# A change to a kernel

A Trainium2 kernel in raw Bass. Each change is traced through the code before it is run; then its result is given, and at the end why.

## The inputs

From the reference program:

~~~python
kernel_name = 'mk_seq_postln_d1_jaxref_r4_3487b8'
~~~

The reference program's inputs, by name, type and shape:

~~~text
L0_attn_x: float32 [8, 512, 256]
L0_attn_c_attn_w: float32 [768, 256]
L0_attn_c_attn_b: float32 [768]
L0_attn_q2l_w: float32 [32, 16]
L0_attn_q2l_b: float32 [32]
L0_attn_kv2l_w: float32 [32, 16]
L0_attn_kv2l_b: float32 [32]
L0_attn_l2o_w: float32 [16, 32]
L0_attn_l2o_b: float32 [16]
L0_attn_wqk_w: float32 [32, 32]
L0_attn_wqk_b: float32 [32]
L0_attn_cproj_w: float32 [256, 256]
L0_attn_cproj_b: float32 [256]
L0_ffn_norm_g: float32 [256]
L0_ffn_norm_b: float32 [256]
L0_ffn_slot_g: float32 [256]
L0_ffn_slot_b: float32 [256]
L0_ffn_scale: float32 [1]
L0_ffn_slot_embeds: float32 [16, 64, 256]
L0_ffn_Wg: float32 [16, 256, 512]
L0_ffn_bg: float32 [16, 512]
L0_ffn_Wu: float32 [16, 256, 512]
L0_ffn_bu: float32 [16, 512]
L0_ffn_Wd: float32 [16, 512, 256]
L0_ffn_bd: float32 [16, 256]
~~~

## The kernel

This version passes the check below. Parts that the changes do not touch are left out, as marked.

~~~python
import concourse.bass as bass
from concourse import mybir
B, T, C = 8, 512, 256
H, HD, L = 16, 16, 32
E, S, F, DO = 16, 64, 512, 256
P = 128
GH = P // L
G = H // GH
NT = T // P
NC = C // P
NS = E * S // P
NF = F // P
# ... lines 13 to 21 left out
QUAD = 4
GROUP_SLOTS = 8
SPAN = G * GROUP_SLOTS
MAX_UNITS = ((0, 0, 4), (1, 0, 4), (2, 0, 2), (2, 2, 2), (3, 0, 2), (3, 2, 2))
EXP_UNITS = ((0, 0, 2), (0, 2, 2), (1, 0, 2), (1, 2, 2), (2, 0, 4), (3, 0, 4))
# ... lines 27 to 31 left out
POOL_AT = {"sin": -27.31, "add": -23.69, "klo": -21.17, "mask": 1.94, "bias": 41.5}
SP_AT = {"xt": -66.0, "x": 31.25, "stack": -19.9, "store": 89.0}
def order(at, front=(), last=(), join=()):
    todo = []
    def add(slot, step):
        todo.append((slot + at[step[0]], len(todo), step))
    for b in range(B):
        for name in at:
            if name in ("lat", "wqk", "neg", "yT", "khi", "qhi", "y", "shuffle", "cos", "qlo", "negmax", "sin", "add", "klo", "stack", "place"):
                for g in range(G):
                    add(SPAN * b + GROUP_SLOTS * g, (name, b, g))
            elif name in ("max", "exp"):
                for g in range(G):
                    for u in range(len(MAX_UNITS)):
                        add(SPAN * b + GROUP_SLOTS * g + UNIT_SLOTS * u, (name, b, g, u))
            elif name in ("pv", "mask"):
                for g in range(G):
                    for j in range(NT):
                        add(SPAN * b + GROUP_SLOTS * g + UNIT_SLOTS * EXP_LAST[j], (name, b, g, j))
            elif name in ("seT", "seh", "sel"):
                for c in range(NC if b == 0 else 0):
                    add(0, (name, b, c))
            elif name not in ("wv", "wlat", "blat", "kvrows", "slotg", "senorm", "sestat", "sescale") or b == 0:
                add(SPAN * b, (name, b))
    attention = [step for _, _, step in sorted(todo)]
    steps, n = [], 0
    for w in range(-2, B):
        for name, ahead, *more in (last if w == B - 1 else front):
            b = ahead if name == "weight" else w + ahead
            if 0 <= b < B:
                left = join[n] if n < len(join) else 0
                while len(attention) > left:
                    steps.append(attention.pop(0))
                steps.append((name, b, *more))
                n += 1
    return steps + attention
def fills(steps):
    free, left = list(range(RING)), [0] * QUAD
    slot_of, turn_of = {}, {}
    last = max(n for n, s in enumerate(steps) if s[0] in MISC_STEPS + ("pv",))
    for n, s in enumerate(steps):
        if n == last:
            free.insert(0, RING)
        if s[0] in PAIR_STEPS:
            r = free.pop(0)
            free.append(r)
# ... lines 78 to 105 stand in the diff
    ALU, ACT, AX = mybir.AluOpType, mybir.ActivationFunctionType, mybir.AxisListType
    pe_steps = order(PE_AT, PE_FRONT, PE_LAST, PE_JOIN)
    slot_of, turn_of, FILLS = fills(pe_steps)
# ... lines 109 to 111 left out
    c2_dram = nc.dram_tensor("c2_dram", (B, P, NS * T), f32).ap()
    sl_dram = nc.dram_tensor("sl_dram", (E, P, NC, B, S), f32).ap()
    KB = 1024
    at = [(nc.sbuf_base + 63) // 64 * 64]
    def place(name, shape, dt, offset=None):
        size = 2 if dt == bf16 else 4
        for n in shape[1:]:
            size *= n
        size = (size + 31) // 32 * 32
        base = at[0] if offset is None else offset
        if offset is None:
            at[0] += size
        assert base + size <= nc.sbuf_usable_end, (name, base + size)
        return nc.alloc_sbuf_tensor_at(name, shape, dt, offset=base)
    ident = place("ident", [P, P], f32)
    rowsum_r = place("rowsum_r", [P, B, NT], f32)
    const_end = at[0]
    ng = place("ng", [P, NC], f32)
    nb_ = place("nb_", [P, NC], f32)
# ... lines 131 to 141 left out
    lat = place("lat", [P, 2, T], f32)
# ... lines 143 to 166 left out
    blat = place("blat", [P, 2, G], f32)
    cpb = place("cpb", [P, C], f32)
    negmax_at = at[0]
    negmax = place("negmax", [P, G, 2, GH, NT], f32)
    zeros = place("zeros", [P, GH, NT], f32)
    mx = place("mx", [P, G, GH, NT], f32)
# ... lines 173 to 177 left out
    sg = place("sg", [P, NC], f32)
    sb_ = place("sb_", [P, NC], f32)
    ss = place("ss", [P, 1], f32)
# ... lines 181 to 189 stand in the diff
    kvr = place("kvr", [L, P], f32)
    l2r = place("l2r", [L, P], f32)
    l2b = place("l2b", [1, P], f32)
# ... lines 193 to 201 left out
    se = place("se", [P, NS, C], f32, temp_at + 18 * KB)
    seT = place("seT", [P, NC, E * S], f32, temp_at + 26 * KB)
    at[0] = attn_at
    z = [place(f"z{i + 1}", [P, NT, C], f32) for i in range(2)]
    zh = [place(f"zh{i}", [P, NT, C], f32r) for i in range(2)]
    zl = [place(f"zl{i}", [P, NT, C], f32r) for i in range(2)]
    xn = place("xn", [P, NC, T], f32)
    xnh = place("xnh", [P, NC, T], f32r)
    xnl = place("xnl", [P, NC, T], f32r)
    s1s, c1, dh, dl = [], [], [], []
# ... lines 212 to 220 left out
    e2 = [place(f"e2{i}", [P, 2, T], f32) for i in range(4)]
# ... lines 222 to 225 left out
    sls = [place(f"sls{i}", [P, NC, 512], f32) for i in range(2)]
# ... lines 227 to 262 left out
    c2 = [place(f"c2{i}", [P, NS, T], f32, raw_at[i]) for i in range(2)]
# ... lines 264 to 270 left out
    ring = [nc.alloc_psum_tensor(f"ring{r}", [P, 2, 512], f32) for r in range(RING)]
    tail = nc.alloc_psum_tensor("tail", [P, 2, 512], f32)
    misc, ybank = tail[:, 0, :], tail[:, 1, :]
    pairs = ring + [tail]
    sem = nc.alloc_semaphore
# ... lines 276 to 280 left out
    pair_filled = [sem(f"pair_filled{r}") for r in range(QUAD)]
    pair_drained = [sem(f"pair_drained{r}") for r in range(QUAD)]
    misc_filled, misc_drained = sem("misc_filled"), sem("misc_drained")
    y_filled, y_drained = sem("y_filled"), sem("y_drained")
# ... lines 285 to 288 left out
    stacked = [sem(f"stacked{g}") for g in range(G)]
    max_placed = [sem(f"max_placed{g}") for g in range(G)]
    neg_ready = sem("neg_ready")
    masked = sem("masked")
    ln_ready, applied = sem("ln_ready"), sem("applied")
    x1_stored, z_stored = sem("x1_stored"), sem("z_stored")
# ... lines 295 to 302 stand in the diff
    bias_loaded = [sem(f"bias_loaded{i}") for i in range(2)]
    w_high, w_low, w_low_pool = sem("w_high"), sem("w_low"), sem("w_low_pool")
    gated, hid_high, hid_low = sem("gated"), sem("hid_high"), sem("hid_low")
    down_filled, down_drained = sem("down_filled"), sem("down_drained")
    eo_placed = [sem(f"eo_placed{i}") for i in range(2)]
    c2_loaded = [[sem(f"c2_loaded{i}_{k}") for k in range(NS // 2)] for i in range(2)]
# ... lines 309 to 313 left out
    def slot(step):
        return slot_of[step]
    def fill_count(step, done=1):
        return turn_of[step] + done
    def misc_count(step, done=1):
        return misc_no[step] + done
    def last_read(engine, g):
        read = ("exp", B - 1, g, len(EXP_UNITS) - 1)
        engine.wait_ge(pair_filled[slot(read)], fill_count(read))
    def group(b, g, done=1):
        return b * G + g + done
    def bcast(ap, shape):
        return ap.to_broadcast(shape)
# ... lines 327 to 344 left out
    def gu_count(p, i, f, done=1):
# ... lines 346 to 352 left out
        nc.tensor.matmul(dst, lh, rh, start=first, stop=False)
        nc.tensor.matmul(dst, ll, rh, start=False, stop=False)
        return nc.tensor.matmul(dst, lh, rl, start=False, stop=last)
    def fp(ap):
        return ap.bitcast(f32)
# ... lines 358 to 365 left out
    with nc.Block() as block:
        @block.sync
        def _(sp):
# ... lines 369 to 389 left out
            def load_weight(p, i, k):
                e = 2 * p + i
                dst, src = (
# ... lines 393 to 402 left out
            for st in order(SP_AT, SP_FRONT, SP_LAST, SP_JOIN):
# ... lines 404 to 413 left out
                elif name == "stack":
                    g, src = st[2], stg[st[2] % 2]
                    sp.wait_ge(misc_drained, misc_count(("wqk", b, g)))
                    sp.wait_ge(k_low, group(b, g))
                    if b:
                        done = ("exp", b - 1, g, len(EXP_UNITS) - 1)
# ... lines 420 to 424 left out
                    )):
                        for h in range(GH):
                            rows = slice(h * L, (h + 1) * L)
# ... lines 428 to 432 left out
                elif name == "z":
                    if b < 2:
                        for read in (("lat", B - 1, G - 1), ("v", B - 1)):
                            sp.wait_ge(pair_filled[slot(read)], fill_count(read))
                        load_z(b)
                    else:
                        sp.wait_ge(pair_filled[slot(("zT", b - 2))], fill_count(("zT", b - 2)))
                        sp.wait_ge(z_low, b - 1)
# ... lines 441 to 447 left out
                elif name == "c2":
                    n = st[2]
                    sp.wait_ge(pair_drained[slot(st)], fill_count(st))
                    sp.dma_start(c2_dram[b, :, 2 * n * T:2 * (n + 1) * T], c2s[n][:, :, :]).then_inc(c2_stored[n], 16)
                elif name == "weight":
                    if st == ("weight", 0, 1):
                        read = ("s1", B - 1, NT - 1)
# ... lines 455 to 462 stand in the diff
                    sp.wait_ge(pair_drained[slot(st)], fill_count(st))
                    for d in range(NC):
                        dst = sl_dram[h * (E // 2):(h + 1) * (E // 2), :, d, b, :].rearrange("e p s -> p e s")
                        sp.dma_start(dst, sls[h][:, d, :].rearrange("p (e s) -> p e s", s=S)).then_inc(sl_stored[h], 16)
# ... lines 467 to 483 left out
            sp.wait_ge(sl_stored[1], B * NC * 16)
# ... lines 485 to 539 left out
        def _(pool):
            nc.gpsimd.memset(ident[:, :], 0.0).then_inc(pool_ready, 1)
# ... lines 542 to 546 left out
            for m in (ident, identb):
# ... lines 548 to 554 left out
            nc.gpsimd.memset(fp(qks[KS_ROWS:KS_ROWS + 2, :, 1, :, :]), 1.0).then_inc(pool_ready, 1)
            pool.wait_ge(pool_ready, POOL_SETUP)
            pool.wait_ge(setup_dve, GBD_DVE)
            g3 = gbd[:, :].rearrange("p (h o) -> p h o", o=HD)
            nc.gpsimd.affine_select(out=g3, in_=g3, compare_op=ALU.is_ge, fill=0.0, base=0,
                                    pattern=[[-HD, P // HD], [0, HD]], channel_multiplier=1).then_inc(gbd_masked, 1)
            pool.wait_ge(gbd_masked, 1)
# ... lines 562 to 568 stand in the diff
                    pool.wait_ge(shuffled, group(b, g))
                    nc.gpsimd.tensor_tensor(out=rot[:, :, :], in0=rot[:, :, :], in1=sin2, op=ALU.mult).then_inc(sined, 1)
                elif name == "add":
                    g = st[2]
                    pool.wait_ge(sined, group(b, g))
                    pool.wait_ge(cosed, group(b, g))
                    nc.gpsimd.tensor_tensor(out=rope[:, :, :], in0=rope[:, :, :], in1=rot[:, :, :], op=ALU.add).then_inc(roped, 1)
                elif name == "klo":
                    g = st[2]
                    pool.wait_ge(k_high, group(b, g))
                    nc.gpsimd.tensor_tensor(out=stg[g % 2][:, 3, :], in0=rope[:, 1, :], in1=fp(stg[g % 2][:, 2, :]),
                                            op=ALU.subtract).then_inc(k_low, 1)
                elif name == "mask":
                    g, j = st[2:]
                    for u, unit in enumerate(EXP_UNITS):
                        if unit[0] == j:
                            done = ("exp", b, g, u)
                            pool.wait_ge(pair_drained[slot(done)], fill_count(done))
                    m = pt[j % 2][:, :, 0:P]
                    nc.gpsimd.affine_select(out=m, in_=m, compare_op=ALU.is_ge, fill=0.0, base=0,
                                            pattern=[[0, GH], [1, P]], channel_multiplier=-1).then_inc(masked, 1)
                elif name == "bias":
                    if b == 0:
                        pool.wait_ge(in_tail, IN_TAIL * 16)
# ... lines 593 to 602 stand in the diff
                nc.gpsimd.tensor_tensor(out=wul[i][:, :, :], in0=wu[i][:, :, :], in1=fp(wuh[i][:, :, :]), op=ALU.subtract).then_inc(w_low_pool, 1)
            def expert(p, i, more):
                if more:
                    split_low(p + i, 1 - i)
                for f in range(NF):
                    n = (2 * p + i) * NF + f
                    pool.wait_ge(hid_high, n + 1)
                    nc.gpsimd.tensor_tensor(out=hl[:, f, :], in0=hid[f % 2][:, :], in1=fp(hh[:, f, :]), op=ALU.subtract).then_inc(hid_low, 1)
# ... lines 611 to 618 left out
        def _(act):
# ... lines 620 to 624 left out
            ):
                act.dma_start(dst, src).then_inc(landed, 16)
# ... lines 627 to 631 left out
            for st in order(ACT_AT, ACT_FRONT, ACT_LAST, ACT_JOIN):
                name, b = st[:2]
                if st in slot_of:
                    tile = pairs[slot(st)]
                    full, empty = pair_filled[slot(st)], pair_drained[slot(st)]
# ... lines 637 to 649 left out
                elif name == "wlat":
                    for w in range(2):
                        act.wait_ge(lat_made, w + 1)
                        for odd in range(2):
                            src = ring[1 + w][:, odd, :].rearrange("p (c m l) -> p c m l", c=NC, m=NC)
# ... lines 655 to 661 left out
                elif name == "seT":
                    c = st[2]
                    act.wait_ge(full, fill_count(st))
                    nc.scalar.activation(seT[:, c, :].rearrange("p (k s) -> p k s", k=2), tile[:, :, :], ACT.Identity,
                                         bias=sb_[:, c:c + 1], scale=sg[:, c:c + 1]).then_inc(empty, 1)
                elif name == "seh":
                    c = st[2]
                    done = ("seT", b, c)
# ... lines 670 to 682 left out
                elif name == "neg":
# ... lines 684 to 687 left out
                    if b:
                        done = ("exp", b - 1, g, len(EXP_UNITS) - 1)
# ... lines 690 to 697 left out
                elif name == "y":
                    g = st[2]
                    act.wait_ge(y_filled, group(b, g))
                    if group(b, g, 0):
                        read = ("yT", b, g - 1) if g else ("yT", b - 1, G - 1)
                        act.wait_ge(misc_filled, misc_count(read))
                    nc.scalar.activation(ys[:, :], ybank[:, :], ACT.Copy).then_inc(y_drained, 1)
                elif name == "yTT":
                    act.wait_ge(full, fill_count(st))
                    if b:
                        read = ("cproj", b - 1)
                        act.wait_ge(pair_filled[slot(read)], fill_count(read))
                    nc.scalar.activation(yT_[:, :, :], tile[:, :, :], ACT.Copy).then_inc(empty, 1)
                elif name == "apply":
                    act.wait_ge(ln_ready, b + 1)
                    act.wait_ge(x1_stored, b * 16)
                    for w, dst in enumerate((x1, x[b % 2])):
                        for t in range(NT):
                            last = nc.scalar.activation(dst[:, t, :], x[b % 2][:, t, :], ACT.Identity, bias=nmean[:, w, t:t + 1], scale=ny[:, w, t:t + 1])
                    last.then_inc(applied, 1)
                elif name == "xn":
                    act.wait_ge(pair_drained[slot(("zT", b))], fill_count(("zT", b)))
                    if b:
                        for t in range(NT):
                            read = ("s1", b - 1, t)
                            act.wait_ge(pair_filled[slot(read)], fill_count(read))
                    nc.scalar.activation(xnh[:, :, :], xn[:, :, :], ACT.Copy).then_inc(xn_high, 1)
                elif name == "zh":
                    act.wait_ge(z_loaded[b % 2], (b // 2 + 1) * 16)
                    if b >= 2:
                        read = ("slots", b - 2, 1)
                        act.wait_ge(pair_filled[slot(read)], fill_count(read))
                    nc.scalar.activation(zh[b % 2][:, :, :], z[b % 2][:, :, :], ACT.Copy).then_inc(z_high, 1)
                elif name == "s1":
                    n = st[2]
                    act.wait_ge(s1_max, b * NT + n + 1)
                    if (b, n) == (0, 0):
                        act.wait_ge(cosed, B * G)
                        act.wait_ge(roped, B * G)
                        act.wait_ge(k_low, B * G)
                        act.wait_ge(misc_filled, misc_count(("wqk", B - 1, G - 1)))
                        for g in range(G):
                            act.wait_ge(stacked[g], B * 3 * GH * 16)
# ... lines 741 to 771 stand in the diff
                    act.wait_ge(c2_stored[n], b * 16)
                    if b == 0 and n < 2:
                        last_read(act, 0)
                    elif b == 0:
                        act.wait_ge(y_filled, B * G)
# ... lines 777 to 782 stand in the diff
                if f == 0:
                    act.wait_ge(bias_loaded[i], (p + 1) * 32)
                nc.scalar.activation(gate[f % 2][:, :], ring[gu_slot(i, f)][:, 0, :], ACT.Gelu, bias=bias_e[i][:, f:f + 1]).then_inc(gated, 1)
            def hid_split(p, i, f):
# ... lines 787 to 789 left out
                nc.scalar.activation(hh[:, f, :], hid[f % 2][:, :], ACT.Copy).then_inc(hid_high, 1)
# ... lines 791 to 829 left out
        def _(dve):
# ... lines 831 to 848 left out
            def blink(ins):
                chain[0] += 1
                ins.then_inc(dve_chain, 1)
                dve.wait_ge(dve_chain, chain[0])
# ... lines 853 to 859 left out
            for st in order(DVE_AT, DVE_FRONT, DVE_LAST, DVE_JOIN):
# ... lines 861 to 924 left out
                elif name == "shuffle":
                    g = st[2]
                    src = ("lat", b, g)
# ... lines 928 to 930 left out
                elif name == "cos":
                    g, src = st[2], ("lat", b, st[2])
                    dve.wait_ge(pair_drained[slot(src)], fill_count(src))
                    dve.wait_ge(k_low, group(b, g, 0))
                    if group(b, g, 0):
                        read = ("wqk", b, g - 1) if g else ("wqk", b - 1, G - 1)
# ... lines 937 to 949 left out
                elif name == "negmax":
                    g = st[2]
                    for r in range(QUAD):
                        done = [fill_count(s) for s in (("max", b, g, u) for u in range(len(MAX_UNITS))) if slot(s) == r]
# ... lines 954 to 959 left out
                elif name == "yT":
                    g = st[2]
                    dve.wait_ge(misc_filled, misc_count(st))
                    if b and g == 0:
                        read = ("yTT", b - 1)
# ... lines 965 to 974 left out
                elif name == "ln":
                    src = ("cproj", b)
                    dve.wait_ge(pair_drained[slot(src)], fill_count(src))
# ... lines 978 to 985 left out
                    blink(nc.vector.tensor_scalar(out=nv[:, 1, :], in0=meanvar[:, 0:NT, 1], scalar1=1.0 + EPS, scalar2=EPS * EPS,
                                                  op0=ALU.mult, op1=ALU.add))
                    rsqrt_of(blink, nv[:, :, :], ny[:, :, :], nt_[:, :, :])
                    nc.vector.scalar_tensor_tensor(out=nmean[:, :, :], in0=bcast(meanvar[:, 0:NT, 0].unsqueeze(1), [P, 2, NT]), scalar=-1.0,
                                                   in1=ny[:, :, :], op0=ALU.mult, op1=ALU.mult).then_inc(ln_ready, 1)
                elif name == "zT":
                    dve.wait_ge(full, fill_count(st))
# ... lines 993 to 995 left out
                    for c in range(NC):
                        last = nc.vector.tensor_scalar(out=xn[:, c, :], in0=tile[:, c, :], scalar1=ng[:, c:c + 1], scalar2=nb_[:, c:c + 1],
                                                       op0=ALU.mult, op1=ALU.add)
                    last.then_inc(empty, 1)
                elif name == "xn":
                    dve.wait_ge(xn_high, b + 1)
                    nc.vector.tensor_tensor(out=xnl[:, :, :], in0=xn[:, :, :], in1=fp(xnh[:, :, :]), op=ALU.subtract).then_inc(xn_low, 1)
                elif name == "s1":
# ... lines 1004 to 1040 stand in the diff
                    dve.wait_ge(sl_stored[h], b * NC * 16)
# ... lines 1042 to 1050 stand in the diff
            assert chain[0] == CHAIN, chain[0]
            def hidden(p, i, f):
                n = (2 * p + i) * NF
                dve.wait_ge(gated, n + f + 1)
                dve.wait_ge(hid_low, n + max(f - 1, 0))
                nc.vector.scalar_tensor_tensor(out=hid[f % 2][:, :], in0=ring[gu_slot(i, f)][:, 1, :], scalar=bias_e[i][:, NF + f:NF + f + 1],
                                               in1=gate[f % 2][:, :], op0=ALU.add, op1=ALU.mult).then_inc(gu_drained[gu_slot(i, f)], 1)
            def drain_down(p, i, tile=tail):
                dve.wait_ge(down_filled, 2 * p + i + 1)
                dve.wait_ge(eo_placed[i], p * 32)
                for m in range(2):
                    last = nc.vector.tensor_tensor(out=est[i][:, 2 * m:2 * m + 2, :], in0=tile[:, m, :].rearrange("p (q o) -> p q o", q=2),
                                                   in1=bcast(bdb[i][:, :].unsqueeze(1), [P, 2, DO]), op=ALU.add)
# ... lines 1064 to 1123 left out
        def _(pe):
            pe.wait_ge(in_lat, IN_LAT * 16)
            nc.tensor.matmul(ring[0][:, 0, 0:P], kvr[:, :], l2r[:, :], start=True, stop=True).then_inc(gbd_made, 1)
            for w in range(2):
                for g in range(G):
                    rows, m = slice(g % 2 * 64, g % 2 * 64 + 64), 2 * w + g // 2
                    for c in range(NC):
                        dst = ring[1 + w][:, g % 2, (c * NC + g // 2) * P:(c * NC + g // 2 + 1) * P]
# ... lines 1132 to 1139 left out
            for st in pe_steps:
# ... lines 1141 to 1245 left out
                elif name == "cproj":
                    src = ("yTT", b)
                    pe.wait_ge(pair_drained[slot(src)], fill_count(src))
# ... lines 1249 to 1254 left out
                    last.then_inc(full, 1)
                elif name == "zT":
                    pe.wait_ge(z_loaded[b % 2], (b // 2 + 1) * 16)
                    for c in range(NC):
                        for t in range(NT):
                            last = nc.tensor.transpose(tile[:, c, t * P:(t + 1) * P], z[b % 2][:, t, c * P:(c + 1) * P], ident[:, :])
                    last.then_inc(full, 1)
                elif name == "s1":
# ... lines 1263 to 1267 left out
                    rows = slice(t * P, (t + 1) * P)
                    for k in range(2):
                        cols = slice(k * 512, (k + 1) * 512)
# ... lines 1271 to 1292 stand in the diff
                    if n == 0:
                        for t in range(NT):
                            src = ("s1", b, t)
                            pe.wait_ge(pair_drained[slot(src)], fill_count(src))
                    for k in range(2):
                        for t in range(NT):
                            last = nc.tensor.transpose(tile[:, k, t * P:(t + 1) * P], c1[b % 2][:, t, (2 * n + k) * P:(2 * n + k + 1) * P], ident[:, :])
# ... lines 1300 to 1308 stand in the diff
                        for t in range(NT):
                            last = mm3(tile[:, d, :], zh[b % 2][:, t, d * P:(d + 1) * P], zl[b % 2][:, t, d * P:(d + 1) * P], dh[h][:, t, :], dl[h][:, t, :],
                                       t == 0, t == NT - 1)
                    last.then_inc(full, 1)
            def gate_up(p, i, f):
                r = gu_slot(i, f)
                pe.wait_ge(gu_drained[r], gu_count(p, i, f, 0))
                if first(p) and i * NF + f < RING:
                    pe.wait_ge(pair_drained[r], FILLS[r])
# ... lines 1318 to 1320 left out
                cols = slice(f * P, (f + 1) * P)
                for k, (wh, wlo) in enumerate(((wgh[i], wgl[i]), (wuh[i], wul[i]))):
                    for c in range(NC):
                        last = mm3(ring[r][:, k, :], wh[:, c, cols], wlo[:, c, cols], slh[i][:, c, :], sll[i][:, c, :], c == 0, c == NC - 1)
                last.then_inc(gu_filled[r], 1)
            def down_step(p, i, tile=tail):
# ... lines 1327 to 1330 left out
                if first(p) and i == 0:
                    pe.wait_ge(pair_drained[RING], FILLS[RING])
                for m in range(B // 2):
                    rows = slice(m * P, (m + 1) * P)
# ... lines 1335 to 1423 left out
~~~

## The check

Each version is built for the chip and then run in the instruction-level simulator with its race detector on. The run must end, and the outputs must be finite and agree with the reference within bounds. A version can fail by a data race, a semaphore race, a deadlock, NaN or inf, wrong values, a read of memory that it has not written, or a refusal by the build. The simulator fills memory that was never written with NaN and refuses most reads of bytes that still belong to an earlier tile.

## Change 1, to the kernel above

~~~diff
--- before.py
+++ after.py
@@ -78,28 +78,29 @@
             slot_of[s], turn_of[s] = r, left[r]
             left[r] += 1
     return slot_of, turn_of, left
-PE_FRONT = (("zT", 1), ("c2", 0, 0), ("c2", 0, 1), ("s2", 0, 0), ("s2", 0, 1), ("s2", 0, 2), ("slots", -1, 1), ("d", 0, 0),
-            ("s2", 0, 3), ("d", 0, 1), ("s1", 1, 0), ("d", 0, 2), ("s1", 1, 1), ("s1", 1, 2), ("d", 0, 3), ("s1", 1, 3),
-            ("slots", 0, 0), ("c2", 0, 2), ("c2", 0, 3))
-ACT_FRONT = (("c2", 0, 0), ("c2", 0, 1), ("xn", 1), ("s2", 0, 0), ("s2", 0, 1), ("s2", 0, 2), ("zh", 1), ("d", 0, 0), ("d", 0, 1),
-             ("s2", 0, 3), ("d", 0, 2), ("s1", 1, 0), ("s1", 1, 1), ("d", 0, 3), ("s1", 1, 2), ("s1", 1, 3), ("c2", 0, 2), ("c2", 0, 3))
-DVE_FRONT = (("zT", 1), ("s2", 0, 0), ("s2", 0, 1), ("s2", 0, 2), ("e2", 0, 0), ("xn", 1), ("e2", 0, 1), ("e2", 0, 2), ("slots", -1, 1),
-             ("s2", 0, 3), ("d", 0, 0), ("d", 0, 1), ("e2", 0, 3), ("s1", 1, 0), ("d", 0, 2), ("s1", 1, 1), ("s1", 1, 2), ("d", 0, 3),
-             ("s1", 1, 3), ("slots", 0, 0), ("rows", 1))
+PE_FRONT = (("topT", 0), ("zT", 1), ("c2", 0, 0), ("c2", 0, 1), ("topB", 0), ("sumT", -1, 1), ("slots", -1, 1), ("sumB", -1, 1),
+            ("c2", 0, 2), ("c2", 0, 3), ("s1", 1, 0), ("s1", 1, 1), ("s1", 1, 2), ("s1", 1, 3), ("sumT", 0, 0), ("slots", 0, 0), ("sumB", 0, 0))
+ACT_FRONT = (("c2", 0, 0), ("c2", 0, 1), ("xn", 1), ("e", 0, 0), ("e", 0, 1), ("sumB", -1, 1), ("c2", 0, 2), ("c2", 0, 3), ("e", 0, 2),
+             ("s1", 1, 0), ("e", 0, 3), ("s1", 1, 1), ("zh", 1), ("s1", 1, 2), ("s1", 1, 3), ("sumB", 0, 0))
+DVE_FRONT = (("topT", 0), ("zT", 1), ("sub", 0, 0), ("sub", 0, 1), ("xn", 1), ("sub", 0, 2), ("sub", 0, 3), ("sumT", -1, 1),
+             ("slots", -1, 1), ("s1", 1, 0), ("s1", 1, 1), ("s1", 1, 2), ("sumT", 0, 0), ("s1", 1, 3), ("slots", 0, 0), ("rows", 1))
+POOL_FRONT = (("lo", 0, 0), ("lo", 0, 1), ("sum", 0, 0), ("lo", 0, 2), ("lo", 0, 3), ("sum", 0, 1), ("zl", 1))
 SP_FRONT = (("c2", 0, 0), ("c2", 0, 1), ("slots", -1, 1), ("z", 2), ("slots", 0, 0), ("c2", 0, 2), ("c2", 0, 3))
-PE_LAST = (("s2", 0, 0), ("s2", 0, 1), ("s2", 0, 2), ("slots", -1, 1), ("d", 0, 0), ("s2", 0, 3), ("d", 0, 1), ("d", 0, 2), ("slots", 0, 0),
-           ("d", 0, 3), ("c2", 0, 0), ("c2", 0, 1), ("c2", 0, 2), ("c2", 0, 3), ("slots", 0, 1))
-ACT_LAST = (("s2", 0, 0), ("s2", 0, 1), ("s2", 0, 2), ("d", 0, 0), ("s2", 0, 3), ("d", 0, 1), ("d", 0, 2), ("weight", 0, 1), ("d", 0, 3),
-            ("weight", 0, 2), ("weight", 0, 3), ("c2", 0, 0), ("c2", 0, 1), ("c2", 0, 2), ("c2", 0, 3), ("weight", 0, 0))
-DVE_LAST = (("s2", 0, 0), ("s2", 0, 1), ("s2", 0, 2), ("e2", 0, 0), ("e2", 0, 1), ("slots", -1, 1), ("s2", 0, 3), ("d", 0, 0), ("e2", 0, 2),
-            ("d", 0, 1), ("e2", 0, 3), ("d", 0, 2), ("slots", 0, 0), ("d", 0, 3), ("weight", 0, 1), ("weight", 0, 3), ("weight", 0, 0), ("slots", 0, 1))
+PE_LAST = (("topT", 0), ("c2", 0, 0), ("c2", 0, 1), ("topB", 0), ("sumT", -1, 1), ("slots", -1, 1), ("sumB", -1, 1), ("c2", 0, 2), ("c2", 0, 3),
+           ("sumT", 0, 0), ("slots", 0, 0), ("sumB", 0, 0), ("sumT", 0, 1), ("slots", 0, 1), ("sumB", 0, 1))
+ACT_LAST = (("c2", 0, 0), ("c2", 0, 1), ("e", 0, 0), ("e", 0, 1), ("sumB", -1, 1), ("e", 0, 2), ("c2", 0, 2), ("c2", 0, 3), ("e", 0, 3),
+            ("weight", 0, 1), ("sumB", 0, 0), ("weight", 0, 2), ("weight", 0, 3), ("sumB", 0, 1), ("weight", 0, 0))
+DVE_LAST = (("topT", 0), ("sub", 0, 0), ("sub", 0, 1), ("sub", 0, 2), ("sub", 0, 3), ("sumT", -1, 1), ("slots", -1, 1),
+            ("sumT", 0, 0), ("weight", 0, 1), ("slots", 0, 0), ("sumT", 0, 1), ("weight", 0, 3), ("weight", 0, 0), ("slots", 0, 1))
+POOL_LAST = (("lo", 0, 0), ("lo", 0, 1), ("sum", 0, 0), ("lo", 0, 2), ("lo", 0, 3), ("sum", 0, 1))
 SP_LAST = (("weight", 0, 1), ("weight", 0, 2), ("weight", 0, 3), ("slots", -1, 1), ("slots", 0, 0), ("weight", 0, 0), ("weight", 1, 0),
            ("c2", 0, 0), ("c2", 0, 1), ("c2", 0, 2), ("c2", 0, 3), ("slots", 0, 1))
-PE_JOIN = (55, 28, 28, 23, 23, 18, 18, 18, 17, 17, 14, 12, 12, 12, 5, 3, 3, 1, 1)
-ACT_JOIN = (29, 23, 18, 18, 15, 14, 12, 12, 12, 11, 10, 10, 9, 9, 8, 8, 3, 2, 1, 1, 1, 1, 1, 1, 1, 1, 1, 1, 1, 1, 1, 1, 1, 1)
-DVE_JOIN = (21, 16, 9, 8, 6, 6, 5, 5, 5, 5, 5, 5, 5, 5, 5, 5, 5, 4, 4, 3, 3, 2, 2, 2, 1)
+PE_JOIN = ()
+ACT_JOIN = ()
+DVE_JOIN = ()
 SP_JOIN = (6, 5, 2, 2, 1, 1, 1, 1, 1, 1)
-PAIR_STEPS = ("lat", "max", "exp", "v", "yTT", "cproj", "wv", "seT", "zT", "s1", "s2", "d", "c2", "slots")
+POOL_JOIN = ()
+PAIR_STEPS = ("lat", "max", "exp", "v", "yTT", "cproj", "wv", "seT", "zT", "s1", "topT", "topB", "sumT", "sumB", "c2", "slots")
 MISC_STEPS = ("wqk", "neg", "yT")
 def block_kernel(nc, a, out):
     f32, f32r, bf16, i32 = mybir.dt.float32, mybir.dt.float32r, mybir.dt.bfloat16, mybir.dt.int32
@@ -181,9 +182,9 @@
     snv, sny, snt, snm = (place(n, [P, 8], f32) for n in ("snv", "sny", "snt", "snm"))
     m1 = place("m1", [P, 2, NT], f32)
     cs = place("cs", [P, 2, NT], f32)
-    m2 = place("m2", [P, NT, 2], f32)
-    es = place("es", [P, NT, 2], f32)
-    res = place("res", [P, NT, 2], f32)
+    m2 = place("m2", [P, NS], f32)
+    es = place("es", [P, NS], f32)
+    res = place("res", [P, NS], f32)
     at[0] = temp_at
     wn = place("wn", [P, 6, C], f32)
     wl = place("wl", [P, 2, P], f32)
@@ -295,8 +296,8 @@
     dve_chain = sem("dve_chain")
     z_loaded = [sem(f"z_loaded{i}") for i in range(2)]
     z_high, z_low, xn_high, xn_low = sem("z_high"), sem("z_low"), sem("xn_high"), sem("xn_low")
-    s1_max, s2_max, rows_ready = sem("s1_max"), sem("s2_max"), sem("rows_ready")
-    e2_ready, d_high = sem("e2_ready"), sem("d_high")
+    s1_max, rows_ready = sem("s1_max"), sem("rows_ready")
+    topped, shifted, e_made, d_low, summed = (sem(n) for n in ("topped", "shifted", "e_made", "d_low", "summed"))
     c2_stored, sl_stored = [sem(f"c2_stored{k}") for k in range(4)], [sem(f"sl_stored{h}") for h in range(2)]
     waited = sem("waited")
     w_loaded = [[sem(f"w_loaded{i}_{k}") for k in range(4)] for i in range(2)]
@@ -455,8 +456,6 @@
                         sp.wait_ge(pair_filled[slot(read)], fill_count(read))
                     elif st[2] == 0:
                         sp.wait_ge(sl_stored[0], B * NC * 16)
-                        read = ("d", B - 1, 1)
-                        sp.wait_ge(pair_filled[slot(read)], fill_count(read))
                     load_weight(0, b, st[2])
                 elif name == "slots":
                     h = st[2]
@@ -562,7 +561,7 @@
             nc.gpsimd.affine_select(out=g3, in_=g3, compare_op=ALU.is_ge, fill=0.0, base=HD - 1,
                                     pattern=[[HD, P // HD], [0, HD]], channel_multiplier=-1).then_inc(gbd_masked, 1)
             pool.wait_ge(in_rope, IN_ROPE * 16)
-            for st in order(POOL_AT):
+            for st in order(POOL_AT, POOL_FRONT, POOL_LAST, POOL_JOIN):
                 name, b = st[:2]
                 if name == "sin":
                     g = st[2]
@@ -593,10 +592,26 @@
                     pool.wait_ge(x_loaded[b % 2], (b // 2 + 1) * 16)
                     nc.gpsimd.tensor_tensor(out=x[b % 2][:, :, :], in0=x[b % 2][:, :, :],
                                             in1=bcast(cpb[:, :].unsqueeze(1), [P, NT, C]), op=ALU.add).then_inc(x_biased, 1)
-            for b in range(B):
-                pool.wait_ge(z_high, b + 1)
-                nc.gpsimd.tensor_tensor(out=zl[b % 2][:, :, :], in0=z[b % 2][:, :, :], in1=fp(zh[b % 2][:, :, :]),
-                                        op=ALU.subtract).then_inc(z_low, 1)
+                elif name == "lo":
+                    u = st[2]
+                    h, rows = u // 2, slice(u % 2 * 2, u % 2 * 2 + 2)
+                    pool.wait_ge(e_made, 4 * b + u + 1)
+                    if b == 0 and u == 0:
+                        last_read(pool, 2)
+                    elif b == 0 and u == 2:
+                        pool.wait_ge(y_filled, B * G)
+                    nc.gpsimd.tensor_tensor(out=dl[h][:, rows, :], in0=e2[u][:, :, :], in1=fp(dh[h][:, rows, :]), op=ALU.subtract).then_inc(d_low, 1)
+                elif name == "sum":
+                    h = st[2]
+                    n = 4 * b + 2 * h + 2
+                    pool.wait_ge(e_made, n)
+                    nc.gpsimd.tensor_tensor(out=e2[2 * h][:, :, :], in0=e2[2 * h][:, :, :], in1=e2[2 * h + 1][:, :, :], op=ALU.add).then_inc(summed, 1)
+                    pool.wait_ge(summed, n - 1)
+                    nc.gpsimd.tensor_tensor(out=e2[2 * h][:, 0, :], in0=e2[2 * h][:, 0, :], in1=e2[2 * h][:, 1, :], op=ALU.add).then_inc(summed, 1)
+                elif name == "zl":
+                    pool.wait_ge(z_high, b + 1)
+                    nc.gpsimd.tensor_tensor(out=zl[b % 2][:, :, :], in0=z[b % 2][:, :, :], in1=fp(zh[b % 2][:, :, :]),
+                                            op=ALU.subtract).then_inc(z_low, 1)
             def split_low(p, i):
                 n = 2 * p + i
                 pool.wait_ge(w_high, n * 4 + (FIRST_SPLITS.index(2) + 1 if first(p) and i == 0 else 3))
@@ -741,31 +756,38 @@
                     elif (b, n) == (1, 0):
                         last_read(act, G - 1)
                         act.wait_ge(y_filled, B * G)
+                    elif b >= 2 and n == 0:
+                        read = ("topB", b - 2)
+                        act.wait_ge(pair_drained[slot(read)], fill_count(read))
                     nc.scalar.activation(s1s[b % 2][:, n, :].rearrange("p (k s) -> p k s", k=2), tile[:, :, :], ACT.Copy)
+                    if n:
+                        act.wait_ge(topped, 3 * b + n)
                     nc.scalar.activation(c1[b % 2][:, n, :].rearrange("p (k s) -> p k s", k=2), tile[:, :, :], ACT.Exp,
                                          bias=m1[:, b % 2, n:n + 1], accum_out=cs[:, b % 2, n:n + 1]).then_inc(empty, 1)
-                elif name == "s2":
-                    n = st[2]
-                    act.wait_ge(s2_max, b * NT + n + 1)
+                elif name == "e":
+                    u = st[2]
+                    h, rows = u // 2, slice(u % 2 * 2, u % 2 * 2 + 2)
+                    if u < 3:
+                        act.wait_ge(shifted, 3 * b + u + 1)
+                    else:
+                        act.wait_ge(pair_drained[slot(("topB", b))], fill_count(("topB", b)))
+                    if b:
+                        read = ("slots", b - 1, h)
+                        act.wait_ge(pair_filled[slot(read)], fill_count(read))
+                    elif u == 0:
+                        last_read(act, 1)
+                    elif u == 2:
+                        act.wait_ge(y_filled, B * G)
+                    nc.scalar.activation(dh[h][:, rows, :], e2[u][:, :, :], ACT.Exp)
+                    nc.scalar.activation(e2[u][:, :, :], e2[u][:, :, :], ACT.Exp).then_inc(e_made, 1)
+                elif name == "sumB":
+                    h = st[2]
+                    act.wait_ge(full, fill_count(st))
+                    act.wait_ge(sl_stored[h], b * NC * 16)
                     if b == 0:
-                        last_read(act, n // 2)
-                    for k in range(2):
-                        done = nc.scalar.activation(e2[n][:, k, :], tile[:, k, :], ACT.Exp, bias=m2[:, n, k:k + 1],
-                                                    accum_out=es[:, n, k:k + 1])
-                    done.then_inc(empty, 1)
-                elif name == "d":
-                    n = st[2]
-                    act.wait_ge(full, fill_count(st))
-                    if b:
-                        read = ("slots", b - 1, n // 2)
+                        read = ("cproj", B - 1)
                         act.wait_ge(pair_filled[slot(read)], fill_count(read))
-                    elif n < 2:
-                        last_read(act, 1)
-                    else:
-                        act.wait_ge(y_filled, B * G)
-                    dst = dh[n // 2][:, :, n % 2 * 256:n % 2 * 256 + 256].rearrange("p n (k s) -> p k n s", k=2)
-                    for k in range(2):
-                        nc.scalar.activation(dst[:, k], tile[:, k, :].rearrange("p (n s) -> p n s", n=NT), ACT.Copy).then_inc(d_high, 1)
+                    nc.scalar.activation(sls[h][:, 1, :], tile[:, 0, :], ACT.Copy).then_inc(empty, 1)
                 elif name == "c2":
                     n = st[2]
                     act.wait_ge(full, fill_count(st))
@@ -777,6 +799,9 @@
                         act.wait_ge(misc_filled, misc_count(("yT", B - 1, G - 1)))
                     nc.scalar.activation(c2s[n][:, :, :], tile[:, :, :], ACT.Copy).then_inc(empty, 1)
                 elif name == "weight":
+                    if st == ("weight", 0, 1):
+                        read = ("topB", B - 2)
+                        act.wait_ge(pair_drained[slot(read)], fill_count(read))
                     split_high(0, b, st[2])
             def gelu(p, i, f):
                 act.wait_ge(gu_filled[gu_slot(i, f)], gu_count(p, i, f))
@@ -1004,37 +1029,43 @@
                     n = st[2]
                     dve.wait_ge(full, fill_count(st))
                     nc.vector.tensor_reduce(out=m1[:, b % 2, n:n + 1], in_=tile[:, :, :], axis=AX.XY, op=ALU.max, negate=True).then_inc(s1_max, 1)
+                    if n:
+                        most = xn[:, :, :].rearrange("p c t -> p (c t)")
+                        if n == 1:
+                            src = ("s1", b, 0)
+                            dve.wait_ge(pair_drained[slot(src)], fill_count(src))
+                        else:
+                            dve.wait_ge(topped, 3 * b + n - 1)
+                        nc.vector.tensor_tensor(out=most, in0=s1s[b % 2][:, 0, :] if n == 1 else most, in1=tile[:, :, :].rearrange("p k s -> p (k s)"),
+                                                op=ALU.max).then_inc(topped, 1)
                 elif name == "rows":
                     for t in range(NT):
                         done = ("s1", b, t)
                         dve.wait_ge(pair_drained[slot(done)], fill_count(done))
                     nc.vector.reciprocal(rowsum_r[:, b, :], cs[:, b % 2, :]).then_inc(rows_ready, 1)
-                elif name == "s2":
-                    n = st[2]
+                elif name == "topT":
                     dve.wait_ge(full, fill_count(st))
-                    nc.vector.tensor_reduce(out=m2[:, n, :], in_=tile[:, :, :], axis=AX.X, op=ALU.max, negate=True).then_inc(s2_max, 1)
-                elif name == "e2":
-                    n = st[2]
-                    src = ("s2", b, n)
-                    dve.wait_ge(pair_drained[slot(src)], fill_count(src))
-                    blink(nc.vector.reciprocal(res[:, n, :], es[:, n, :]))
-                    for k in range(2):
-                        last = nc.vector.tensor_scalar(out=e2[n][:, k, :], in0=e2[n][:, k, :], scalar1=res[:, n, k:k + 1],
-                                                       scalar2=None, op0=ALU.mult)
-                    last.then_inc(e2_ready, 1)
-                elif name == "d":
-                    n = st[2]
-                    dve.wait_ge(d_high, 2 * (b * NT + n + 1))
-                    if b == 0 and n < 2:
-                        last_read(dve, 2)
-                    elif b == 0:
-                        dve.wait_ge(y_filled, B * G)
-                    cols = slice(n % 2 * 256, n % 2 * 256 + 256)
-                    for k in range(2):
-                        last = nc.vector.tensor_tensor(out=dl[n // 2][:, :, cols].rearrange("p n (k s) -> p k n s", k=2)[:, k],
-                                                       in0=tile[:, k, :].rearrange("p (n s) -> p n s", n=NT),
-                                                       in1=fp(dh[n // 2][:, :, cols]).rearrange("p n (k s) -> p k n s", k=2)[:, k], op=ALU.subtract)
-                    last.then_inc(empty, 1)
+                    nc.vector.tensor_reduce(out=m2[:, :], in_=tile[:, :, :].rearrange("p k (j q) -> p (k j) q", q=P), axis=AX.X, op=ALU.max,
+                                            negate=True).then_inc(empty, 1)
+                elif name == "sub":
+                    u = st[2]
+                    h, rows = u // 2, slice(u % 2 * 2, u % 2 * 2 + 2)
+                    src = ("topB", b)
+                    if u == 0:
+                        dve.wait_ge(pair_filled[slot(src)], fill_count(src))
+                    if b == 0 and u % 2 == 0:
+                        last_read(dve, h)
+                    elif u % 2 == 0:
+                        read = ("sumT", b - 1, h)
+                        dve.wait_ge(pair_filled[slot(read)], fill_count(read))
+                    nc.vector.tensor_tensor(out=e2[u][:, :, :], in0=s1s[b % 2][:, rows, h * 512:(h + 1) * 512],
+                                            in1=bcast(pairs[slot(src)][:, h, :].unsqueeze(1), [P, 2, 512]),
+                                            op=ALU.add).then_inc(shifted if u < 3 else pair_drained[slot(src)], 1)
+                elif name == "sumT":
+                    n = slice(st[2] * 4, st[2] * 4 + 4)
+                    dve.wait_ge(full, fill_count(st))
+                    blink(nc.vector.tensor_reduce(out=es[:, n], in_=tile[:, 0, :].rearrange("p (j q) -> p j q", q=P), axis=AX.X, op=ALU.add))
+                    nc.vector.reciprocal(res[:, n], es[:, n]).then_inc(empty, 1)
                 elif name == "slots":
                     h = st[2]
                     dve.wait_ge(full, fill_count(st))
@@ -1042,9 +1073,13 @@
                     if b == 0:
                         read = ("cproj", B - 1)
                         dve.wait_ge(pair_filled[slot(read)], fill_count(read))
+                    dve.wait_ge(pair_drained[slot(("sumB", b, h))], fill_count(("sumB", b, h)))
                     for d in range(NC):
-                        last = nc.vector.tensor_scalar(out=sls[h][:, d, :], in0=tile[:, d, :], scalar1=ng[:, d:d + 1], scalar2=nb_[:, d:d + 1],
-                                                       op0=ALU.mult, op1=ALU.add)
+                        last = nc.vector.scalar_tensor_tensor(out=sls[h][:, d, :], in0=tile[:, d, :], scalar=ng[:, d:d + 1], in1=sls[h][:, 1, :],
+                                                              op0=ALU.mult, op1=ALU.mult)
+                    blink(last)
+                    for d in range(NC):
+                        last = nc.vector.tensor_scalar(out=sls[h][:, d, :], in0=sls[h][:, d, :], scalar1=nb_[:, d:d + 1], scalar2=None, op0=ALU.add)
                     last.then_inc(empty, 1)
                 elif name == "weight":
                     split_low(0, b, st[2])
@@ -1271,22 +1306,30 @@
                         for c in range(NC):
                             last = mm3(tile[:, k, :], xnh[:, c, rows], xnl[:, c, rows], seh[:, c, cols], sel_[:, c, cols], c == 0, c == NC - 1)
                     last.then_inc(full, 1)
-                elif name == "s2":
-                    n = st[2]
-                    if n == 0:
-                        for t in range(NT):
-                            src = ("s1", b, t)
-                            pe.wait_ge(pair_drained[slot(src)], fill_count(src))
-                    for k in range(2):
-                        for t in range(NT):
-                            last = nc.tensor.transpose(tile[:, k, t * P:(t + 1) * P], s1s[b % 2][:, t, (2 * n + k) * P:(2 * n + k + 1) * P], ident[:, :])
-                    last.then_inc(full, 1)
-                elif name == "d":
-                    n = st[2]
-                    pe.wait_ge(e2_ready, b * NT + n + 1)
-                    for k in range(2):
-                        for t in range(NT):
-                            last = nc.tensor.transpose(tile[:, k, t * P:(t + 1) * P], e2[n][:, k, t * P:(t + 1) * P], ident[:, :])
+                elif name == "topT":
+                    pe.wait_ge(topped, 3 * b + 3)
+                    most = xn[:, :, :].rearrange("p c t -> p (c t)")
+                    for n in range(NS):
+                        last = nc.tensor.transpose(tile[:, n // 4, n % 4 * P:(n % 4 + 1) * P], most[:, n * P:(n + 1) * P], ident[:, :])
+                    last.then_inc(full, 1)
+                elif name == "topB":
+                    src = ("topT", b)
+                    pe.wait_ge(pair_drained[slot(src)], fill_count(src))
+                    for n in range(NS):
+                        last = nc.tensor.transpose(tile[:, n // 4, n % 4 * P:(n % 4 + 1) * P], bcast(m2[:, n:n + 1], [P, P]), ident[:, :])
+                    last.then_inc(full, 1)
+                elif name == "sumT":
+                    h = st[2]
+                    pe.wait_ge(summed, 4 * b + 2 * h + 2)
+                    for j in range(4):
+                        last = nc.tensor.transpose(tile[:, 0, j * P:(j + 1) * P], e2[2 * h][:, 0, j * P:(j + 1) * P], ident[:, :])
+                    last.then_inc(full, 1)
+                elif name == "sumB":
+                    h = st[2]
+                    src = ("sumT", b, h)
+                    pe.wait_ge(pair_drained[slot(src)], fill_count(src))
+                    for j in range(4):
+                        last = nc.tensor.transpose(tile[:, 0, j * P:(j + 1) * P], bcast(res[:, 4 * h + j:4 * h + j + 1], [P, P]), ident[:, :])
                     last.then_inc(full, 1)
                 elif name == "c2":
                     n = st[2]
@@ -1300,9 +1343,7 @@
                     last.then_inc(full, 1)
                 elif name == "slots":
                     h = st[2]
-                    for n in (2 * h, 2 * h + 1):
-                        src = ("d", b, n)
-                        pe.wait_ge(pair_drained[slot(src)], fill_count(src))
+                    pe.wait_ge(d_low, 4 * b + 2 * h + 2)
                     if h == 0:
                         pe.wait_ge(z_low, b + 1)
                     for d in range(NC):
~~~

### Trace

**Step 1. Hunks in diff order.**
- Order tables: `s2`, `d`, `e2` leave; `topT`, `topB`, `sumT`, `sumB`, `sub`, `e`, `lo`, `sum`, `zl` enter. PE, ACT and DVE joins are emptied, Pool gains lists, and `PAIR_STEPS` changes.
- `m2`, `es`, `res` go from [P,4,2] to [P,8], the same bytes.
- Semaphores: three leave, five enter.
- SP: the wait on `("d", B - 1, 1)` before weight 0 goes.
- Pool: `lo`, `sum`, `zl` become steps.
- ACT: `s1` gains waits; `e`, `sumB` and one weight wait are added.
- DVE: `s1` builds a running maximum in `xn`; `topT`, `sub`, `sumT` and a new `slots` are added.
- PE: transposes for the maxima and sums; `slots` waits on `d_low`.

**Step 2. Order and PSUM turns.** With an empty join, `left` is 0, so attention is emitted before the first front step. The tail pair is inserted at the last misc or pv step, so front steps rotate over four pairs. A middle window on PE is topT 0, zT 1, c2 2-3, topB 4, sumT 5, slots 6, sumB 7, c2 8-9, s1 10-13, sumT 14, slots 15, sumB 16. Can slots block sumB, since slots drains only after sumB? They are adjacent and hold different pairs. sumB at 7 needs c2 at 3 drained, and ACT does that earlier. sumB at 16 needs s1 at 12, drained by ACT before its `sumB`. c2 at 8 needs topB at 4, drained by DVE's `sub` 3. No cycle appears.

**Step 3. First and last windows.** On PE, ACT and DVE, at w=-1 only zT, s1 and their helpers for b=0 survive. At w=0 the rotation is topT 0, zT 1, c2 2-3, topB 4, c2 5-6, s1 7-10, sumT 11, slots 12, sumB 13; s1 at 8 needs `sub` 3, which precedes s1 on DVE. In the last window sumT(B-1,0) at 9 reuses the pair of slots at 5, drained earlier on DVE. DVE's weight 1 needs ACT's weight 1, which precedes ACT's sumB(B-1,0). These orders advance.

**Step 4. Counts.** `topped` rises three per batch: n=1,2,3 reach 3b+1..3b+3, and PE asks 3b+3. `shifted` rises three per batch, and u=3 uses topB's drain. `sum` makes two increments: h=0 reaches 4b+1 then 4b+2, matching `n - 1` with n=4b+2; h=1 reaches 4b+3 then 4b+4. `d_low` at slots is 4b+2 or 4b+4, matching `lo`. The removed `blink` ran 4B=32 times; the new ones run 2B in `sumT` and 2B in `slots`, again 32, so `assert chain[0] == CHAIN` holds.

**Step 5. Arithmetic.** The elementwise maximum over four token blocks is transposed, and a reduction over 128 gives the negated column maximum. The transpose of `bcast(m2[:,n:n+1],[P,P])` places it along each row. `sub` reads `s1s` columns h*512 with bank h. Pool reduces four token rows to one, `sumT` reduces partitions after transposing, and `sumB` spreads reciprocals. `slots` multiplies by ng and the reciprocal: d=0 reads row 1 before d=1 overwrites it, then nb is added after `blink`. This equals the normalised form. Each DVE operation has at most one tensor from PSUM, and Pool touches only SBUF.

**Step 6. Reuse of e2, dh, dl, s1s.** Does `sub` at b read s1s rows 1..3 before ACT wrote them? `rows` waits for every `("s1", b, t)` drain and precedes `topT` on DVE. Rewriting s1s at b>=2 waits for topB(b-2) drained. Rewriting e2 waits for sumT(b-1,h) filled, which follows `summed`. Rewriting dh waits for slots(b-1,h) filled, which follows `d_low`; dl inherits this through `e_made`. First-batch guards keep the former groups: h for e2, 1 for dh, 2 for dl, and `y_filled` for the second halves. sls row 1 waits on `sl_stored[h]`.

**Step 7. xn as scratch.** At n=1 DVE writes xn. ACT's copy out of it finished, because DVE's `xn` waited on `xn_high`. zT(b+1) overwrites xn after DVE's `topT(b)` saw its pair filled, so PE had read it. Within the step, n=2 and n=3 wait on `topped`.

**Step 8. Weight loads.** For weight 0, `sl_stored[0]` in full implies slots, sumB, sumT and `summed` for (B-1,0), so e2[0] and e2[1] are free without the old wait. Weight 1 still waits only for `("s1", B - 1, NT - 1)` filled. That once ended uses of the xnh/xnl inputs; now xn is written and read afterwards. Whether raw weights lie over xn is decided in omitted lines, so this stays an open risk.

**Step 9. Two readers of one s1 tile.** For n>=1 DVE issues `tensor_reduce(... in_=tile ...)` incrementing `s1_max`, then `tensor_tensor(... in1=tile ...)` incrementing `topped`. ACT waits `s1_max`, runs `activation(s1s..., tile, Copy)`, and only then executes `act.wait_ge(topped, 3 * b + n)`. Take b=0, n=2. After the reduction DVE needs only topped>=1, already reached, so its maximum over both banks starts directly. ACT is released by the same `s1_max` and starts copying the same two banks. No wait orders these two reads; `topped` orders only the Exp. For n=1 DVE also waits for s1(b,0) drained, which ACT completed before reaching n=1, so the overlap is equally open there. The Trainium skill's "PSUM — Partial Sum Buffer" page says ScalarE and VectorE reads of one bank and quadrant collide, reads against reads included, with wrong data and an error. The replaced `d` step kept such readers apart with `d_high`, and old `s1` had one DVE read finished before ACT began.

**Step 10. Is there any hidden order?** The two instructions sit on different engines, and the release for both is the end of the reduction. The operands cover all 128 partitions and both banks, so no quadrant or bank separates them. Only a checker that ignores pairs of reads would let this through.

**Step 11. Weighing.** Counts, pair turns, arithmetic and reuse of e2, dh and s1s close. Ranked first is the unordered ACT and DVE access to each s1 tile for n>=1, met from batch 0; second is the possible overlap of weight loads with xn. Both would be reported as conflicting accesses. The expected result is a bank conflict, with real doubt about whether concurrent reads are reported.

Verdict before the run: it fails with a data race (chance of passing: 45 in 100).

### Result

The version deadlocked.

~~~text
DeadlockException: Deadlock detected!
simulate(): machine quiescent with 23 timeline(s) still parked — deadlock:
  core 0 I-10316: parked on SemWait { wait: SyncWait { sync_type: semaphore, id: 161, ant_name: Some("xn_low"), wait_mode: sem_ge_imm, wait_value: Some(1), wait_reg: None }, receive_overhead_ns: 12 }
  core 0 I-1871: parked on SemWait { wait: SyncWait { sync_type: semaphore, id: 158, ant_name: Some("z_high"), wait_mode: sem_ge_imm, wait_value: Some(1), wait_reg: None }, receive_overhead_ns: 35 }
  core 0 I-3249: parked on SemWait { wait: SyncWait { sync_type: semaphore, id: 153, ant_name: Some("x1_stored"), wait_mode: sem_ge_imm, wait_value: Some(112), wait_reg: None }, receive_overhead_ns: 8 }
[cut]
~~~

## Trying a fix

ACT stands at `act.wait_ge(x1_stored, b * 16)` with b = 7, which gives 112: seven stored batches. The other two printed waits are consequences: `xn_low` 1 is likely PE's s1 for batch 0, and `z_high` 1 is Pool's `zl` for batch 0; ACT's `xn` and `zh` follow apply 7. The rest is cut. The change emptied `ACT_JOIN`, so ACT runs all attention before its first front step. The kept `SP_JOIN` gives the third SP front step, c2 (0, 0), a `left` of 2. By `SP_AT`, stores 6 and 7 are the two steps left. SP therefore waits for ACT's c2 drain before store 6, while ACT waits for store 6 before it reaches c2. A repair must put both stores before c2. The first two join entries place only `z` 0 and 1, whose waits name attention fills, so they can stay; the rest must go.

~~~diff
--- before.py
+++ after.py
@@ -99,5 +99,5 @@
 ACT_JOIN = ()
 DVE_JOIN = ()
-SP_JOIN = (6, 5, 2, 2, 1, 1, 1, 1, 1, 1)
+SP_JOIN = (6, 5)
 POOL_JOIN = ()
 PAIR_STEPS = ("lat", "max", "exp", "v", "yTT", "cproj", "wv", "seT", "zT", "s1", "topT", "topB", "sumT", "sumB", "c2", "slots")
~~~

After `z` 1, `left` falls to 0, so stores 6 and 7 precede c2 (0, 0) on SP, and apply 7 gets its 112. The loads of `z` 0 and 1 keep their places, and no count or byte of space changes. The windows behind the deadlock have not run yet: weight loads may overlie `xn`, now read by the last topT, and the ACT and DVE reads of one s1 tile remain unordered. Those hidden faults are the main doubt; the pair turns look acyclic. Chance of passing: 62 in 100.

The patched version failed with a data race.

~~~text
PsumBankConflict: PSUM bank conflict (core 0): Activation READ(tail) and the earlier DVE READ(tail) both use PSUM bank 6, partitions 0-31, and nothing orders them: the earlier instruction is DVE instruction #668 and engine Activation is only synchronized with DVE instructions through #667. Two engines may not access one 2048-byte PSUM bank within the same 32-partition quadrant at the same time, reads included and whether or not their bytes overlap (here partitions 0-127 on DVE and 0-127 on Activation): the bank is one single-ported RAM per partition and the hardware does not arbitrate. On trn2 the NEFF runs to completion and NRT reports TRAINIUM_NC_ERROR_TYPE_PSUM_COLLISION (NRT_EXEC_COMPLETED_WITH_ERR, code 1004), a colliding read can return corrupted data and a colliding Activation or DVE write is mostly dropped; measured for every pairing of a PE write, an Activation read or write and a DVE read or write in one block, clean across quadrants and across banks. Order the two with a semaphore wait, or put them on different banks. (neuron-cc's scheduler fences such pairs, in a pass con
~~~

### A second try, on top of the first

The first try cured the deadlock; a second fault that it hid now shows, the one ranked first in step 9. The message puts an ACT read of `tail` beside DVE instruction #668 on PSUM bank 6, with ACT synchronized only through #667. These are likely DVE's `tensor_tensor` into `most` and the `tensor_reduce` before it, whose `s1_max` increment frees ACT's Copy; the text is cut after that. The change placed `act.wait_ge(topped, 3 * b + n)` only before the Exp. The repair here puts that wait before the Copy, for n = 1 to 3 in every batch. DVE's maximum needs nothing from ACT's same step: n = 1 asks for the drain of s1 (b, 0), and later n ask for `topped`. No other printed tile has readers on both engines.

~~~diff
--- before.py
+++ after.py
@@ -760,7 +760,7 @@
                         read = ("topB", b - 2)
                         act.wait_ge(pair_drained[slot(read)], fill_count(read))
-                    nc.scalar.activation(s1s[b % 2][:, n, :].rearrange("p (k s) -> p k s", k=2), tile[:, :, :], ACT.Copy)
                     if n:
                         act.wait_ge(topped, 3 * b + n)
+                    nc.scalar.activation(s1s[b % 2][:, n, :].rearrange("p (k s) -> p k s", k=2), tile[:, :, :], ACT.Copy)
                     nc.scalar.activation(c1[b % 2][:, n, :].rearrange("p (k s) -> p k s", k=2), tile[:, :, :], ACT.Exp,
                                          bias=m1[:, b % 2, n:n + 1], accum_out=cs[:, b % 2, n:n + 1]).then_inc(empty, 1)
~~~

`topped` 3b+n marks the end of DVE's second read, so Copy and Exp both follow it, and the pair's drain follows both engines. At n = 0 the reduction is the only DVE read, and `s1_max` covers it. No count changes, and no cycle arises, since the drain of s1 (b, 0) comes earlier on ACT. The remaining risk is an unseen overlap of weight 1 with `xn` in left-out placements, or another fault in windows not yet run. Chance of passing: 76 in 100.

The patched version passed the check.

The runs confirm both faults and both cures; the patched version was not run on a chip. ACT's Copy no longer overlaps DVE's maximum. "must put both stores before c2" and "the rest must go" are false: store 6 alone gives the 112, so third and fourth entries of 1 suffice. The ranking is step 11's. "No other printed tile" is false: `gelu` and `hidden` read separate banks of one ring pair, ordered by `gated`.

## Why change 1 failed

Each queue issues in order and its waits block, so a step that another queue needs in order to reach its later phase may not stand behind a wait on that phase. This comes from the code and message; a chip would hang too. Before, ACT's c2(0,0) came with 12 attention steps left. The PSUM page forbids unordered reads of one bank and quadrant by two engines; the old `s1` had one DVE read, which `s1_max` covered.

The trace in hindsight. Step 3 closed with "These orders advance", after step 2's "No cycle appears", having run PE, ACT and DVE against each other only. Step 1 recorded that those three joins were emptied and did not ask about the unchanged `SP_JOIN`. No step expanded the SP order. The printed `SP_AT`, `order`, `act.wait_ge(x1_stored, b * 16)` and the SP c2 wait were enough to show the cycle, given that the left-out `store` step is what raises `x1_stored`, by 16 a batch. The value 112 and the cure bear that out.

Steps 9 and 10 found the second fault, the unordered ACT and DVE reads of one s1 tile. ACT's s1 steps stood behind the parked apply(7), so the first run did not reach it. With the deadlock gone, the checker reported read against read, which settles step 11's doubt and bears out its expected bank conflict for the second run, not the first. In the patched version ACT waits `topped` before its Copy.

Step 8's open risk over xn is not touched by either patch, and the patched version was not refused for it. The recounts in step 4 hold, 32 `blink` calls on each side.

To carry over. When a change moves the point where one engine's queue switches from one phase to the next, expand the merged order of every queue, the DMA-issuing one included, and check each wait that crosses the phases, even where that queue's table is unchanged. When it adds an access to a PSUM tile, check that every two accesses by different engines to one bank and quadrant are ordered, in either direction. A wait that covers only the first of an engine's two reads leaves the second open.
